# A change to a kernel

A Trainium2 kernel in raw Bass. Each change is traced through the code before it is run; then its result is given, and at the end why.

## The inputs

From the reference program:

~~~python
kernel_name = 'mk_cond_seq_d1_seqx_r8_8a38e0'
_drawn_inputs = setup_inputs
def setup_inputs(seed: int=0):
    np.random.seed(seed)
    _w = jnp.asarray
    def _rec_inputs():
        import jax
        import jax.numpy as jnp
        _rk = jax.random.key(seed)
        x = 7.22e-05 + 1 * jax.random.normal(jax.random.fold_in(_rk, 1), (128, 32, 128), jnp.float32)
        _lenS = 32 - jax.random.randint(jax.random.fold_in(_rk, 7), (128,), 0, max(1, 32 // 4) + 1, jnp.int32)
        _lenS2 = 32 - jax.random.randint(jax.random.fold_in(_rk, 8), (128,), 0, max(1, 32 // 4) + 1, jnp.int32)
        cond_1024 = 0.0061147 + 1.02565 * jax.random.normal(jax.random.fold_in(_rk, 11), (128, 128), jnp.float32)
        return (x, cond_1024)
    x, cond_1024 = _rec_inputs()
    def _L0_cond_setup():
        import jax, jax.numpy as jnp
        import numpy as np
        B, L, D, NH, MLP = (4, 256, 128, 16, 512)
        KD = D // NH
        EPS = 1e-05
        def layer_norm(x, scale=None):
            mu = jnp.mean(x, axis=-1, keepdims=True)
            var = jnp.var(x, axis=-1, keepdims=True)
            y = (x - mu) * jax.lax.rsqrt(var + EPS)
            return y * scale if scale is not None else y
        def rotary_pos_emb(x):
            dim, seq = (x.shape[-1], x.shape[-2])
            inv_freqs = 10000.0 ** (-jnp.arange(0, dim, 2, dtype=jnp.float32) / dim)
            grid = jnp.arange(seq, dtype=jnp.float32)[:, None] * inv_freqs[None, :]
            sin = jnp.repeat(jnp.sin(grid), 2, axis=-1)
            cos = jnp.repeat(jnp.cos(grid), 2, axis=-1)
            x1, x2 = (x[..., ::2], x[..., 1::2])
            xs = jnp.stack([-x2, x1], axis=-1).reshape(x.shape)
            return x * cos + xs * sin
        key = jax.random.key(seed)
        ks = jax.random.split(key, 11)
        def lin(k, fan_in, fan_out):
            return jax.random.normal(k, (fan_in, fan_out), jnp.float32) / np.sqrt(fan_in)
        return {'x': jax.random.normal(ks[0], (B, L, D), jnp.float32), 't_emb': jax.random.normal(ks[1], (B, 1, D), jnp.float32), 'w_scale': lin(ks[2], D, D), 'w_offset': lin(ks[3], D, D), 'wq': lin(ks[4], D, D), 'wk': lin(ks[5], D, D), 'wv': lin(ks[6], D, D), 'wo': lin(ks[7], D, D), 'mlp_ln_scale': jnp.ones((D,), jnp.float32), 'w1': lin(ks[8], D, MLP), 'w2': lin(ks[9], MLP, D)}
    _L0_cond_all = _L0_cond_setup()
    _L0_cond_in = {k: v for k, v in _L0_cond_all.items() if k in ('w_scale', 'w_offset', 'wq', 'wk', 'wv', 'wo', 'mlp_ln_scale', 'w1', 'w2')}
    del _L0_cond_all
    return {'x': x, 'cond_1024': cond_1024, 'L0_cond_w_scale': _L0_cond_in['w_scale'], 'L0_cond_w_offset': _L0_cond_in['w_offset'], 'L0_cond_wq': _L0_cond_in['wq'], 'L0_cond_wk': _L0_cond_in['wk'], 'L0_cond_wv': _L0_cond_in['wv'], 'L0_cond_wo': _L0_cond_in['wo'], 'L0_cond_mlp_ln_scale': _L0_cond_in['mlp_ln_scale'], 'L0_cond_w1': _L0_cond_in['w1'], 'L0_cond_w2': _L0_cond_in['w2']}
def setup_inputs(seed=0):
    import zlib
    import numpy as np
    out = dict(_drawn_inputs(seed))
    spreads = {'L0_cond_mlp_ln_scale': (1.0, 0.2)}
    factors = {}
    for name, (base, spread) in spreads.items():
        noise = np.random.default_rng([zlib.crc32(name.encode()), seed]).standard_normal(out[name].shape)
        drawn = base * np.exp(spread * noise) if base else spread * noise
        out[name] = jnp.asarray(drawn.astype(out[name].dtype))
    for name, factor in factors.items():
        out[name] = (out[name] * factor).astype(out[name].dtype)
    return out
~~~

## The kernel

This version passes the check below.

~~~python
from contextlib import ExitStack
import numpy as np
import concourse.bass as bass
from concourse import mybir
F32 = mybir.dt.float32
ALU = mybir.AluOpType
ACT = mybir.ActivationFunctionType
AX_X = mybir.AxisListType.X
P = 128
BATCH, SEQ, DIM = 128, 32, 128
HEADS = 16
HEAD_DIM = DIM // HEADS
HALF = HEAD_DIM // 2
HIDDEN = 512
CHUNKS = HIDDEN // P
EPS = 1e-5
TILE_BATCHES = P // SEQ
TILES = BATCH * SEQ // P
ST = 4
STEPS = TILES // ST
ST_TOKENS = ST * P
ST_BATCHES = ST * TILE_BATCHES
V_COLS = HEAD_DIM + 1
V_BLOCK = HEADS * V_COLS
ACT_HEADS = 7
def build(nc, x, cond, w_scale, w_offset, wqk, wv, wo, ln_scale, w1, w2, rope, head_mask, identity, out):
    ctx = ExitStack()
    with ctx:
        def sb(name, shape):
            return ctx.enter_context(nc.sbuf_tensor(name, shape, F32))
        def pb(name, cols):
            return ctx.enter_context(nc.psum_tensor(name, [P, cols], F32))
        def sem(name):
            return ctx.enter_context(nc.semaphore(name))
        x_sb = sb("x_sb", [P, TILES, DIM])
        x1_sb = sb("x1_sb", [P, TILES, DIM])
        cond_sb = sb("cond_sb", [P, DIM])
        wsc_sb = sb("wsc_sb", [P, DIM])
        wof_sb = sb("wof_sb", [P, DIM])
        wqk_sb = sb("wqk_sb", [P, 2 * DIM])
        wv_sb = sb("wv_sb", [P, DIM])
        wo_sb = sb("wo_sb", [P, DIM])
        lns_sb = sb("lns_sb", [P, 1])
        w1_sb = sb("w1_sb", [P, HIDDEN])
        w1s_sb = sb("w1s_sb", [P, HIDDEN])
        w2_sb = sb("w2_sb", [P, CHUNKS, DIM])
        rope_sb = sb("rope_sb", [P, 2, HEAD_DIM])
        mask_sb = sb("mask_sb", [P, HEADS])
        ident = sb("ident", [P, P])
        condT = sb("condT", [P, BATCH])
        scaleT = sb("scaleT", [P, BATCH])
        offT = sb("offT", [P, BATCH])
        eps_sb = sb("eps_sb", [P, TILES])
        half_neg = sb("half_neg", [P, TILES])
        stats_x = sb("stats_x", [P, TILES, 6])
        mv_x = sb("mv_x", [P, TILES, 2])
        veps_x = sb("veps_x", [P, TILES])
        rstd_x = sb("rstd_x", [P, TILES])
        stats = [sb(f"stats{u}", [P, ST, 6]) for u in range(2)]
        mv = [sb(f"mv{u}", [P, ST, 2]) for u in range(2)]
        veps = [sb(f"veps{u}", [P, ST]) for u in range(2)]
        rstd = [sb(f"rstd{u}", [P, ST]) for u in range(2)]
        xn = sb("xn", [P, ST, DIM])
        hs = sb("hs", [P, ST_TOKENS])
        hT = [sb(f"hT{u}", [P, ST_TOKENS]) for u in range(2)]
        rope_a = sb("rope_a", [P, ST * 2 * DIM])
        rope_b = sb("rope_b", [P, ST * 2 * DIM])
        qk_rot = sb("qk_rot", [P, ST * 2 * DIM])
        qT = [sb(f"qT{u}", [P, ST_TOKENS]) for u in range(2)]
        kT = sb("kT", [P, ST_TOKENS])
        k_spread = [sb(f"k_spread{u}", [P, HEADS, ST_TOKENS]) for u in range(2)]
        v_diag = [sb(f"v_diag{u}", [P, ST, TILE_BATCHES, HEADS, V_COLS]) for u in range(2)]
        neg_max = [sb(f"neg_max{u}", [P, HEADS]) for u in range(2)]
        shifted = [sb(f"shifted{u}", [P, HEADS * SEQ]) for u in range(2)]
        expd = [sb(f"expd{u}", [P, HEADS * SEQ]) for u in range(2)]
        eT = [sb(f"eT{u}", [P, HEADS * SEQ]) for u in range(2)]
        recip = sb("recip", [P, ST * HEADS])
        y_sb = sb("y_sb", [P, ST_TOKENS])
        yT = sb("yT", [P, ST_TOKENS])
        gelu = [sb(f"gelu{u}", [P, CHUNKS, ST_TOKENS]) for u in range(2)]
        bank_t = pb("bank_t", 512)
        bank_v = pb("bank_v", 512)
        bank_qk = pb("bank_qk", 1024)
        bank_log = [pb(f"bank_log{u}", 512) for u in range(2)]
        bank_pv = [pb(f"bank_pv{u}", 512) for u in range(2)]
        hidden_bank = [bank_qk[:, 0:512], bank_qk[:, 512:1024], bank_log[0][:, :], bank_log[1][:, :]]
        s_x_first = sem("x_first")
        s_x_rest = sem("x_rest")
        s_setup = sem("setup_loaded")
        s_attn_w = sem("attn_weights_loaded")
        s_mlp_w = sem("mlp_weights_loaded")
        s_half = sem("exponent_set")
        s_vzero = sem("v_diag_zeroed")
        s_vones = sem("v_diag_ones")
        s_condT_ps = sem("condT_in_psum")
        s_condT = sem("condT_ready")
        s_mod_ps = sem("modulation_in_psum")
        s_mod = sem("modulation_ready")
        s_w1s = sem("w1_scaled")
        s_stats = sem("stats_done")
        s_mv = sem("mean_var_done")
        s_veps = sem("var_eps_done")
        s_rstd = sem("rstd_ready")
        s_xn = sem("normed_ready")
        s_xnT = sem("normedT_in_psum")
        s_hs = sem("scaled_ready")
        s_hT = sem("hT_ready")
        s_qk = sem("qk_in_psum")
        s_v = sem("v_in_psum")
        s_rope = sem("rope_products_ready")
        s_rot = sem("qk_rotated")
        s_qkT = sem("qkT_in_psum")
        s_qT = sem("qT_ready")
        s_kT = sem("kT_ready")
        s_spread_a = sem("k_spread_by_act")
        s_spread_p = sem("k_spread_by_pool")
        s_vd = sem("v_diag_ready")
        s_log = sem("logits_in_psum")
        s_max = sem("max_done")
        s_shift = sem("logits_shifted")
        s_exp = sem("exp_done")
        s_eT = sem("expT_ready")
        s_pv = sem("pv_in_psum")
        s_recip = sem("recip_done")
        s_y = sem("y_normalised")
        s_yT = sem("yT_ready")
        s_wo = sem("proj_in_psum")
        s_x1 = sem("x1_ready")
        b_stats = sem("mlp_stats_done")
        b_mv = sem("mlp_mean_var_done")
        b_veps = sem("mlp_var_eps_done")
        b_rstd = sem("mlp_rstd_ready")
        b_n = sem("mlp_normed_ready")
        b_nT_ps = sem("mlp_normedT_in_psum")
        b_nT = sem("mlp_normedT_ready")
        b_h = sem("hidden_in_psum")
        b_g = sem("gelu_ready")
        b_o = sem("mlp_out_in_psum")
        b_res = sem("result_ready")
        s_store = sem("result_stored")
        x_t = x.rearrange("(t b) l d -> (b l) t d", b=TILE_BATCHES)
        out_t = out.rearrange("(t b) l d -> (b l) t d", b=TILE_BATCHES)
        block = ctx.enter_context(nc.Block())
        @block.sync
        def _(sp):
            sp.dma_start(x_sb[:, 0:ST, :], x_t[:, 0:ST, :]).then_inc(s_x_first, 16)
            sp.dma_start(ident[:, :], identity).then_inc(s_setup, 16)
            sp.dma_start(cond_sb[:, :], cond).then_inc(s_setup, 16)
            sp.dma_start(wsc_sb[:, :], w_scale).then_inc(s_setup, 16)
            sp.dma_start(wof_sb[:, :], w_offset).then_inc(s_setup, 16)
            sp.dma_start(wqk_sb[:, :], wqk).then_inc(s_attn_w, 16)
            sp.dma_start(wv_sb[:, :], wv).then_inc(s_attn_w, 16)
            sp.dma_start(rope_sb[:, :, :], rope).then_inc(s_attn_w, 16)
            sp.dma_start(mask_sb[:, :], head_mask).then_inc(s_attn_w, 16)
            sp.dma_start(wo_sb[:, :], wo).then_inc(s_attn_w, 16)
            sp.dma_start(x_sb[:, ST:TILES, :], x_t[:, ST:TILES, :]).then_inc(s_x_rest, 16)
            sp.dma_start(w1_sb[:, :], w1).then_inc(s_mlp_w, 16)
            sp.dma_start(lns_sb[:, :], ln_scale).then_inc(s_mlp_w, 16)
            sp.dma_start(w2_sb[:, :, :], w2.rearrange("(c p) n -> p c n", p=P)).then_inc(s_mlp_w, 16)
            with sp.Fori(0, STEPS) as g:
                sp.wait_ge(b_res, g + 1)
                sp.dma_start(out_t[:, bass.ds(ST * g, ST), :],
                             x1_sb[:, bass.ds(ST * g, ST), :]).then_inc(s_store, 16)
            sp.wait_ge(s_store, 16 * STEPS)
        @block.vector
        def _(dve):
            def x_statistics(m0, m1, count):
                tiles = range(ST * m0, ST * m1)
                for t in tiles:
                    last = nc.vector.bn_stats(stats_x[:, t, :], x_sb[:, t, :])
                last.then_inc(s_stats, 1)
                dve.wait_ge(s_stats, count)
                for t in tiles:
                    last = nc.vector.bn_aggr(mv_x[:, t, :], stats_x[:, t, :])
                last.then_inc(s_mv, 1)
            def normalise(m):
                dve.wait_ge(s_xnT, m)
                for t in range(ST):
                    k = ST * m + t
                    last = nc.vector.tensor_scalar(xn[:, t, :], x_sb[:, k, :], mv_x[:, bass.ds(k, 1), 0],
                                                   rstd_x[:, bass.ds(k, 1)], ALU.subtract, ALU.mult)
                last.then_inc(s_xn, 1)
            def modulate(m):
                dve.wait_ge(s_xnT, m + 1)
                dve.wait_ge(s_hT, m)
                nc.vector.tensor_tensor(
                    hs[:, :].rearrange("p (b l) -> p b l", l=SEQ),
                    bank_t[:, :].rearrange("p (b l) -> p b l", l=SEQ),
                    scaleT[:, bass.ds(ST_BATCHES * m, ST_BATCHES)].unsqueeze(2).to_broadcast([P, ST_BATCHES, SEQ]),
                    ALU.mult).then_inc(s_hs, 1)
            rope_n = ST * 2 * HEADS
            rope_src = bank_qk[:, :].rearrange("p (n d) -> p n d", d=HEAD_DIM)
            def rotate_cos(m):
                dve.wait_ge(s_qk, m + 1)
                dve.wait_ge(s_rot, m)
                nc.vector.tensor_tensor(rope_a[:, :].rearrange("p (n d) -> p n d", d=HEAD_DIM), rope_src,
                                        rope_sb[:, 0:1, :].to_broadcast([P, rope_n, HEAD_DIM]), ALU.mult)
            def rotate_sin(m):
                b = rope_b[:, :].rearrange("p (n d) -> p n d", d=HEAD_DIM)
                nc.vector.tensor_tensor(b[:, :, 0:HALF], rope_src[:, :, HALF:HEAD_DIM],
                                        rope_sb[:, 1:2, 0:HALF].to_broadcast([P, rope_n, HALF]), ALU.mult)
                nc.vector.tensor_tensor(b[:, :, HALF:HEAD_DIM], rope_src[:, :, 0:HALF],
                                        rope_sb[:, 1:2, HALF:HEAD_DIM].to_broadcast([P, rope_n, HALF]),
                                        ALU.mult).then_inc(s_rope, 1)
            def shift(m, t):
                src = bank_log[t % 2][:, :].rearrange("p (h k) -> p h k", k=SEQ)
                dve.wait_ge(s_log, ST * m + t + 1)
                nc.vector.tensor_reduce(neg_max[t % 2][:, :], src, axis=AX_X, op=ALU.max,
                                        negate=True).then_inc(s_max, 1)
                if t >= 2:
                    dve.wait_ge(s_exp, ST * m + t - 1)
                else:
                    dve.wait_ge(s_exp, ST * m)
                dve.wait_ge(s_max, ST * m + t + 1)
                nc.vector.tensor_tensor(shifted[t % 2][:, :].rearrange("p (h k) -> p h k", k=SEQ), src,
                                        neg_max[t % 2][:, :].unsqueeze(2).to_broadcast([P, HEADS, SEQ]),
                                        ALU.add).then_inc(s_shift, 1)
            def transpose_exp(m, t):
                dve.wait_ge(s_exp, ST * m + t + 1)
                if t >= 2:
                    dve.wait_ge(s_pv, ST * m + t - 1)
                else:
                    dve.wait_ge(s_pv, ST * m)
                nc.vector.transpose(eT[t % 2][:, :], expd[t % 2][:, :]).then_inc(s_eT, 1)
            def divide(m, pair):
                n = 2 * TILE_BATCHES * 4
                src = bank_pv[pair][:, 0:n * V_COLS].rearrange("p (n c) -> p n c", c=V_COLS)
                rec = recip[:, n * pair:n * (pair + 1)]
                dve.wait_ge(s_pv, ST * m + 2 * pair + 2)
                nc.vector.reciprocal(rec.unsqueeze(2), src[:, :, HEAD_DIM:V_COLS]).then_inc(s_recip, 1)
                dve.wait_ge(s_recip, 2 * m + pair + 1)
                nc.vector.tensor_tensor(
                    y_sb[:, 2 * P * pair:2 * P * (pair + 1)].rearrange("p (n d) -> p n d", d=HEAD_DIM),
                    src[:, :, 0:HEAD_DIM], rec.unsqueeze(2).to_broadcast([P, n, HEAD_DIM]),
                    ALU.mult).then_inc(s_y, 1)
            def transpose_y(m):
                dve.wait_ge(s_y, 2 * m + 2)
                nc.vector.transpose(yT[:, :], y_sb[:, :]).then_inc(s_yT, 1)
            def residual(m):
                dve.wait_ge(s_wo, m + 1)
                nc.vector.tensor_tensor(x1_sb[:, bass.ds(ST * m, ST), :],
                                        bank_t[:, :].rearrange("p (t d) -> p t d", d=DIM),
                                        x_sb[:, bass.ds(ST * m, ST), :], ALU.add).then_inc(s_x1, 1)
            def body(m, behind, ahead2, ahead3):
                shift(m, 0)
                if ahead3:
                    normalise(m + 3)
                transpose_exp(m, 0)
                shift(m, 1)
                if behind:
                    divide(m - 1, 1)
                    transpose_y(m - 1)
                transpose_exp(m, 1)
                shift(m, 2)
                if ahead3:
                    modulate(m + 3)
                if ahead2:
                    rotate_cos(m + 2)
                transpose_exp(m, 2)
                shift(m, 3)
                if ahead2:
                    rotate_sin(m + 2)
                if behind:
                    residual(m - 1)
                divide(m, 0)
                transpose_exp(m, 3)
            nc.vector.memset(eps_sb[:, :], EPS).then_inc(s_half, 1)
            nc.vector.memset(half_neg[:, :], -0.5).then_inc(s_half, 1)
            dve.wait_ge(s_x_first, 16)
            x_statistics(0, 1, 1)
            for u in range(2):
                nc.vector.memset(v_diag[u][:, :, :, :, :], 0.0).then_inc(s_vzero, 1)
            dve.wait_ge(s_rstd, 1)
            normalise(0)
            dve.wait_ge(s_condT_ps, 1)
            nc.vector.tensor_copy(condT[:, :], bank_pv[0][:, 0:BATCH]).then_inc(s_condT, 1)
            dve.wait_ge(s_vzero, 2)
            for u in range(2):
                for b in range(TILE_BATCHES):
                    last = nc.vector.memset(
                        v_diag[u][SEQ * b:SEQ * (b + 1), :, b, :, HEAD_DIM:V_COLS], 1.0)
            last.then_inc(s_vones, 1)
            dve.wait_ge(s_mod_ps, 2)
            nc.vector.tensor_copy(scaleT[:, :], bank_pv[0][:, 0:BATCH]).then_inc(s_mod, 1)
            nc.vector.tensor_copy(offT[:, :], bank_pv[0][:, BATCH:2 * BATCH]).then_inc(s_mod, 1)
            dve.wait_ge(s_mod, 2)
            modulate(0)
            dve.wait_ge(s_x_rest, 16)
            x_statistics(1, 3, 2)
            dve.wait_ge(s_attn_w, 80)
            rotate_cos(0)
            rotate_sin(0)
            dve.wait_ge(s_rstd, 2)
            normalise(1)
            modulate(1)
            normalise(2)
            rotate_cos(1)
            rotate_sin(1)
            modulate(2)
            x_statistics(3, STEPS, 3)
            dve.wait_ge(s_rstd, 3)
            body(0, False, True, True)
            with dve.Fori(0, 2) as i:
                for u in range(2):
                    body(2 * i + 1 + u, True, True, True)
            body(STEPS - 3, True, True, False)
            body(STEPS - 2, True, False, False)
            body(STEPS - 1, True, False, False)
            divide(STEPS - 1, 1)
            transpose_y(STEPS - 1)
            residual(STEPS - 1)
            def norm_stats(g, u):
                for t in range(ST):
                    last = nc.vector.bn_stats(stats[u][:, t, :], x1_sb[:, ST * g + t, :])
                last.then_inc(b_stats, 1)
            def norm_aggregate(u):
                for t in range(ST):
                    last = nc.vector.bn_aggr(mv[u][:, t, :], stats[u][:, t, :])
                last.then_inc(b_mv, 1)
            def mlp_normalise(g, u):
                dve.wait_ge(b_rstd, g + 1)
                dve.wait_ge(b_nT_ps, g)
                for t in range(ST):
                    last = nc.vector.tensor_scalar(xn[:, t, :], x1_sb[:, ST * g + t, :], mv[u][:, t, 0:1],
                                                   rstd[u][:, t:t + 1], ALU.subtract, ALU.mult)
                last.then_inc(b_n, 1)
            def mlp_norm(g, u):
                norm_stats(g, u)
                dve.wait_ge(b_stats, g + 1)
                norm_aggregate(u)
                mlp_normalise(g, u)
            def mlp_residual(g, u):
                dve.wait_ge(b_o, g + 1)
                nc.vector.tensor_tensor(x1_sb[:, bass.ds(ST * g, ST), :], bank_pv[u][:, :].rearrange("p (t d) -> p t d", d=DIM),
                                        x1_sb[:, bass.ds(ST * g, ST), :], ALU.add).then_inc(b_res, 1)
            dve.wait_ge(s_mlp_w, 48)
            nc.vector.tensor_scalar(w1s_sb[:, :], w1_sb[:, :], lns_sb[:, 0:1], None, ALU.mult).then_inc(s_w1s, 1)
            dve.wait_ge(s_x1, STEPS)
            for g in range(3):
                mlp_norm(g, g % 2)
            norm_stats(3, 1)
            dve.wait_ge(b_stats, 4)
            norm_aggregate(1)
            with dve.Fori(0, STEPS // 2 - 2) as i:
                for u in range(2):
                    g = 2 * i + u
                    norm_stats(g + 4, u)
                    dve.wait_ge(b_stats, g + 5)
                    mlp_residual(g, u)
                    norm_aggregate(u)
                    mlp_normalise(g + 3, 1 - u)
            mlp_normalise(STEPS - 1, 1)
            for g in range(STEPS - 4, STEPS):
                mlp_residual(g, g % 2)
        @block.gpsimd
        def _(pool):
            def x_inv_sigma(m0, m1, count):
                k = slice(ST * m0, ST * m1)
                pool.wait_ge(s_mv, count)
                nc.gpsimd.tensor_tensor(veps_x[:, k].unsqueeze(2), mv_x[:, k, 1:2], eps_sb[:, k].unsqueeze(2),
                                        ALU.add).then_inc(s_veps, 1)
                pool.wait_ge(s_veps, count)
                nc.gpsimd.tensor_tensor(rstd_x[:, k], veps_x[:, k], half_neg[:, k], ALU.pow).then_inc(s_rstd, 1)
            def inv_sigma(g, u):
                pool.wait_ge(b_mv, g + 1)
                nc.gpsimd.tensor_tensor(veps[u][:, :].unsqueeze(2), mv[u][:, :, 1:2], eps_sb[:, 0:ST].unsqueeze(2),
                                        ALU.add).then_inc(b_veps, 1)
                pool.wait_ge(b_veps, g + 1)
                nc.gpsimd.tensor_tensor(rstd[u][:, :], veps[u][:, :], half_neg[:, 0:ST], ALU.pow).then_inc(b_rstd, 1)
            def add_offset(m, u, reuse):
                pool.wait_ge(s_hs, m + 1)
                if reuse:
                    pool.wait_ge(s_v, m - 1)
                nc.gpsimd.tensor_tensor(
                    hT[u][:, :].rearrange("p (b l) -> p b l", l=SEQ),
                    hs[:, :].rearrange("p (b l) -> p b l", l=SEQ),
                    offT[:, bass.ds(ST_BATCHES * m, ST_BATCHES)].unsqueeze(2).to_broadcast([P, ST_BATCHES, SEQ]),
                    ALU.add).then_inc(s_hT, 1)
            def rotate_add(m):
                pool.wait_ge(s_rope, m + 1)
                pool.wait_ge(s_qkT, m)
                nc.gpsimd.tensor_tensor(qk_rot[:, :], rope_a[:, :], rope_b[:, :], ALU.add).then_inc(s_rot, 1)
            def spread(m, u, reuse):
                pool.wait_ge(s_kT, m + 1)
                if reuse:
                    pool.wait_ge(s_log, ST * (m - 1))
                nc.gpsimd.tensor_tensor(k_spread[u][:, ACT_HEADS, :], kT[:, :],
                                        mask_sb[:, ACT_HEADS:ACT_HEADS + 1].to_broadcast([P, ST_TOKENS]), ALU.mult)
                for h in range(ACT_HEADS + 1, HEADS):
                    last = nc.gpsimd.tensor_scalar(k_spread[u][:, h, :], kT[:, :], mask_sb[:, h:h + 1], 0.0,
                                                   ALU.mult, ALU.add)
                last.then_inc(s_spread_p, 1)
            def body(m, u, reuse, ahead2, ahead3):
                rotate_add(m + 1)
                spread(m + 1, 1 - u, reuse)
                if ahead3:
                    add_offset(m + 3, 1 - u, True)
            pool.wait_ge(s_half, 2)
            x_inv_sigma(0, 1, 1)
            pool.wait_ge(s_mod, 2)
            add_offset(0, 0, False)
            x_inv_sigma(1, 3, 2)
            rotate_add(0)
            add_offset(1, 1, False)
            pool.wait_ge(s_attn_w, 80)
            spread(0, 0, False)
            add_offset(2, 0, True)
            x_inv_sigma(3, STEPS, 3)
            body(0, 0, False, True, True)
            with pool.Fori(0, 2) as i:
                for u in range(2):
                    body(2 * i + 1 + u, 1 - u, True, True, True)
            body(STEPS - 3, 1, True, True, False)
            body(STEPS - 2, 0, True, False, False)
            with pool.Fori(0, STEPS // 2) as i:
                for u in range(2):
                    inv_sigma(2 * i + u, u)
        @block.scalar
        def _(act):
            def place_v(m, u, reuse):
                act.wait_ge(s_v, m + 1)
                if reuse:
                    act.wait_ge(s_pv, ST * (m - 1))
                for b in range(TILE_BATCHES):
                    rows = slice(SEQ * b, SEQ * (b + 1))
                    last = nc.scalar.activation(
                        v_diag[u][rows, :, b, :, 0:HEAD_DIM],
                        bank_v[rows, :].rearrange("p (t h d) -> p t h d", h=HEADS, d=HEAD_DIM), ACT.Copy)
                last.then_inc(s_vd, 1)
            def evict_qkT(m, u, reuse):
                act.wait_ge(s_qkT, m + 1)
                if reuse:
                    act.wait_ge(s_log, ST * (m - 1))
                nc.scalar.activation(qT[u][:, :], bank_qk[:, 0:512], ACT.Copy,
                                     scale=float(DIM) ** -0.5).then_inc(s_qT, 1)
                act.wait_ge(s_spread_p, m)
                act.wait_ge(s_spread_a, m)
                nc.scalar.activation(kT[:, :], bank_qk[:, 512:1024], ACT.Copy).then_inc(s_kT, 1)
            def spread(m, u, first, last_head):
                if first == 0:
                    act.wait_ge(s_kT, m + 1)
                for h in range(first, last_head):
                    last = nc.scalar.activation(k_spread[u][:, h, :], kT[:, :], ACT.Copy,
                                                scale=mask_sb[:, h:h + 1])
                if last_head == ACT_HEADS:
                    last.then_inc(s_spread_a, 1)
            def exponentiate(m, t):
                act.wait_ge(s_shift, ST * m + t + 1)
                if t >= 2:
                    act.wait_ge(s_eT, ST * m + t - 1)
                else:
                    act.wait_ge(s_eT, ST * m)
                nc.scalar.activation(expd[t % 2][:, :], shifted[t % 2][:, :], ACT.Exp).then_inc(s_exp, 1)
            act.wait_ge(s_vones, 1)
            place_v(0, 0, False)
            act.wait_ge(s_attn_w, 80)
            evict_qkT(0, 0, False)
            spread(0, 0, 0, ACT_HEADS)
            def body(m, u, reuse):
                evict_qkT(m + 1, 1 - u, reuse)
                exponentiate(m, 0)
                spread(m + 1, 1 - u, 0, 3)
                exponentiate(m, 1)
                place_v(m + 1, 1 - u, reuse)
                exponentiate(m, 2)
                spread(m + 1, 1 - u, 3, ACT_HEADS)
                exponentiate(m, 3)
            body(0, 0, False)
            with act.Fori(0, 2) as i:
                for u in range(2):
                    body(2 * i + 1 + u, 1 - u, True)
            body(STEPS - 3, 1, True)
            body(STEPS - 2, 0, True)
            for t in range(ST):
                exponentiate(STEPS - 1, t)
            def evict_nT(g):
                act.wait_ge(b_nT_ps, g + 1)
                act.wait_ge(b_h, CHUNKS * g)
                nc.scalar.activation(hT[0][:, :], bank_t[:, :], ACT.Copy).then_inc(b_nT, 1)
            def gelus(g, u, reuse):
                for c in range(CHUNKS):
                    act.wait_ge(b_h, CHUNKS * g + c + 1)
                    if reuse and c == 0:
                        act.wait_ge(b_o, g - 1)
                    nc.scalar.activation(gelu[u][:, c, :], hidden_bank[c], ACT.Gelu_apprx_tanh).then_inc(b_g, 1)
            act.wait_ge(s_v, STEPS)
            evict_nT(0)
            gelus(0, 0, False)
            evict_nT(1)
            gelus(1, 1, False)
            with act.Fori(1, STEPS // 2) as i:
                for u in range(2):
                    evict_nT(2 * i + u)
                    gelus(2 * i + u, u, True)
        @block.tensor
        def _(pe):
            def transpose_norm(m):
                pe.wait_ge(s_xn, m + 1)
                pe.wait_ge(s_hs, m)
                for t in range(ST):
                    last = nc.tensor.transpose(bank_t[:, P * t:P * (t + 1)], xn[:, t, :], ident[:, :])
                last.then_inc(s_xnT, 1)
            def project_qk(m, u):
                pe.wait_ge(s_hT, m + 1)
                pe.wait_ge(s_kT, m)
                pe.wait_ge(s_qT, m)
                for t in range(ST):
                    last = nc.tensor.matmul(bank_qk[:, 2 * DIM * t:2 * DIM * (t + 1)], hT[u][:, P * t:P * (t + 1)],
                                            wqk_sb[:, :], start=True, stop=True)
                last.then_inc(s_qk, 1)
            def project_v(m, u):
                pe.wait_ge(s_vd, m)
                for t in range(ST):
                    last = nc.tensor.matmul(bank_v[:, DIM * t:DIM * (t + 1)], hT[u][:, P * t:P * (t + 1)],
                                            wv_sb[:, :], start=True, stop=True)
                last.then_inc(s_v, 1)
            def transpose_qk(m):
                pe.wait_ge(s_rot, m + 1)
                for j in range(2):
                    for t in range(ST):
                        c = 2 * DIM * t + DIM * j
                        last = nc.tensor.transpose(bank_qk[:, 512 * j + P * t:512 * j + P * (t + 1)],
                                                   qk_rot[:, c:c + DIM], ident[:, :])
                last.then_inc(s_qkT, 1)
            def logits(m, u, t):
                if t == 0:
                    pe.wait_ge(s_qT, m + 1)
                    pe.wait_ge(s_spread_a, m + 1)
                    pe.wait_ge(s_spread_p, m + 1)
                if t >= 2:
                    pe.wait_ge(s_shift, ST * m + t - 1)
                else:
                    pe.wait_ge(s_shift, ST * m)
                for b in range(TILE_BATCHES):
                    c = P * t + SEQ * b
                    last = nc.tensor.matmul(bank_log[t % 2][SEQ * b:SEQ * (b + 1), :], qT[u][:, c:c + SEQ],
                                            k_spread[u][:, :, c:c + SEQ], start=True, stop=True)
                last.then_inc(s_log, 1)
            def first_y(m):
                return 0 if isinstance(m, int) and m == 0 else 2 * m - 1
            def weigh(m, u, t):
                if t == 0:
                    pe.wait_ge(s_vd, m + 1)
                    pe.wait_ge(s_y, first_y(m))
                if t == 2:
                    pe.wait_ge(s_y, 2 * m)
                pe.wait_ge(s_eT, ST * m + t + 1)
                for g in range(4):
                    for j in range(4):
                        h = 4 * j + g
                        base = (t % 2) * TILE_BATCHES * 4 * V_COLS
                        dst = bank_pv[t // 2][SEQ * j:SEQ * (j + 1), base:base + TILE_BATCHES * 4 * V_COLS]
                        dst = dst.rearrange("p (b g c) -> p b g c", b=TILE_BATCHES, g=4)[:, :, g, :]
                        last = nc.tensor.matmul(dst, eT[t % 2][:, SEQ * h:SEQ * (h + 1)],
                                                v_diag[u][:, t, :, h, :], start=True, stop=True)
                last.then_inc(s_pv, 1)
            def project_out(m, ahead):
                pe.wait_ge(s_yT, m + 1)
                if ahead:
                    pe.wait_ge(s_hs, m + 5)
                else:
                    pe.wait_ge(s_x1, m)
                for t in range(ST):
                    last = nc.tensor.matmul(bank_t[:, DIM * t:DIM * (t + 1)], yT[:, P * t:P * (t + 1)],
                                            wo_sb[:, :], start=True, stop=True)
                last.then_inc(s_wo, 1)
            def body(m, u, behind, ahead1, ahead2, ahead3):
                logits(m, u, 1)
                if ahead1:
                    transpose_qk(m + 1)
                if behind:
                    weigh(m - 1, 1 - u, 3)
                logits(m, u, 2)
                if ahead3:
                    transpose_norm(m + 3)
                weigh(m, u, 0)
                if ahead2:
                    project_qk(m + 2, u)
                logits(m, u, 3)
                weigh(m, u, 1)
                if ahead2:
                    project_v(m + 2, u)
                if behind:
                    project_out(m - 1, ahead3)
                if ahead1:
                    logits(m + 1, 1 - u, 0)
                weigh(m, u, 2)
            pe.wait_ge(s_setup, 64)
            nc.tensor.transpose(bank_pv[0][:, 0:BATCH], cond_sb[:, :], ident[:, :]).then_inc(s_condT_ps, 1)
            pe.wait_ge(s_condT, 1)
            nc.tensor.matmul(bank_pv[0][:, 0:BATCH], wsc_sb[:, :], condT[:, :], start=True,
                             stop=True).then_inc(s_mod_ps, 1)
            nc.tensor.matmul(bank_pv[0][:, BATCH:2 * BATCH], wof_sb[:, :], condT[:, :], start=True,
                             stop=True).then_inc(s_mod_ps, 1)
            transpose_norm(0)
            pe.wait_ge(s_attn_w, 80)
            project_qk(0, 0)
            project_v(0, 0)
            transpose_norm(1)
            transpose_qk(0)
            transpose_norm(2)
            project_qk(1, 1)
            project_v(1, 1)
            logits(0, 0, 0)
            body(0, 0, False, True, True, True)
            with pe.Fori(0, 2) as i:
                for u in range(2):
                    body(2 * i + 1 + u, 1 - u, True, True, True, True)
            body(STEPS - 3, 1, True, True, True, False)
            body(STEPS - 2, 0, True, True, False, False)
            body(STEPS - 1, 1, True, False, False, False)
            weigh(STEPS - 1, 1, 3)
            project_out(STEPS - 1, False)
            def transpose_mlp_norm(g):
                pe.wait_ge(b_n, g + 1)
                pe.wait_ge(b_nT, g)
                for t in range(ST):
                    last = nc.tensor.transpose(bank_t[:, P * t:P * (t + 1)], xn[:, t, :], ident[:, :])
                last.then_inc(b_nT_ps, 1)
            def hidden(g):
                pe.wait_ge(b_nT, g + 1)
                for c in range(CHUNKS):
                    pe.wait_ge(b_g, CHUNKS * g)
                    nc.tensor.matmul(hidden_bank[c], w1s_sb[:, P * c:P * (c + 1)], hT[0][:, :], start=True,
                                     stop=True).then_inc(b_h, 1)
            def down(g, u, reuse):
                pe.wait_ge(b_g, CHUNKS * (g + 1))
                if reuse:
                    pe.wait_ge(b_res, g - 1)
                for t in range(ST):
                    for c in range(CHUNKS):
                        last = nc.tensor.matmul(bank_pv[u][:, DIM * t:DIM * (t + 1)],
                                                gelu[u][:, c, P * t:P * (t + 1)], w2_sb[:, c, :],
                                                start=(c == 0), stop=(c == CHUNKS - 1))
                last.then_inc(b_o, 1)
            pe.wait_ge(s_mlp_w, 48)
            pe.wait_ge(s_w1s, 1)
            transpose_mlp_norm(0)
            hidden(0)
            transpose_mlp_norm(1)
            for g in range(2):
                hidden(g + 1)
                transpose_mlp_norm(g + 2)
                down(g, g, False)
            with pe.Fori(1, STEPS // 2 - 1) as i:
                for u in range(2):
                    g = 2 * i + u
                    hidden(g + 1)
                    transpose_mlp_norm(g + 2)
                    down(g, u, True)
            hidden(STEPS - 1)
            down(STEPS - 2, 0, True)
            down(STEPS - 1, 1, True)
def _constants():
    freq = 10000.0 ** (-np.arange(0, HEAD_DIM, 2, dtype=np.float32) / HEAD_DIM)
    grid = (np.arange(P, dtype=np.float32) % SEQ)[:, None] * freq[None, :].astype(np.float32)
    cos, sin = np.cos(grid).astype(np.float32), np.sin(grid).astype(np.float32)
    rope = np.stack([np.concatenate([cos, cos], 1), np.concatenate([-sin, sin], 1)], 1)
    mask = (np.arange(P)[:, None] // HEAD_DIM == np.arange(HEADS)[None, :]).astype(np.float32)
    return np.ascontiguousarray(rope, np.float32), mask, np.eye(P, dtype=np.float32)
def kernel(**inputs):
    import concourse.bacc as bacc
    from concourse.bass_utils import run_bass_kernel_spmd as run
    pre = "L0_cond_"
    order = np.concatenate([h * HEAD_DIM + np.concatenate([np.arange(0, HEAD_DIM, 2), np.arange(1, HEAD_DIM, 2)])
                            for h in range(HEADS)])
    wq, wk = (np.asarray(inputs[pre + n])[:, order] for n in ("wq", "wk"))
    rope, mask, eye = _constants()
    arrays = {
        "x_in": np.asarray(inputs["x"]),
        "cond_in": np.asarray(inputs["cond_1024"]),
        "w_scale_in": np.asarray(inputs[pre + "w_scale"]),
        "w_offset_in": np.asarray(inputs[pre + "w_offset"]),
        "wqk_in": np.concatenate([wq, wk], 1),
        "wv_in": np.asarray(inputs[pre + "wv"]),
        "wo_in": np.asarray(inputs[pre + "wo"]),
        "ln_scale_in": np.asarray(inputs[pre + "mlp_ln_scale"]).reshape(DIM, 1),
        "w1_in": np.asarray(inputs[pre + "w1"]),
        "w2_in": np.asarray(inputs[pre + "w2"]),
        "rope_in": rope,
        "head_mask_in": mask,
        "identity_in": eye,
    }
    arrays = {n: np.ascontiguousarray(a) for n, a in arrays.items()}
    nc = bacc.Bacc("TRN2", target_bir_lowering=False, num_devices=1)
    args = [nc.dram_tensor(n, a.shape, mybir.dt.from_np(a.dtype), kind="ExternalInput").ap() for n, a in arrays.items()]
    out = nc.dram_tensor("block_out", (BATCH, SEQ, DIM), F32, kind="ExternalOutput").ap()
    build(nc, *args, out)
    r = run(nc, [arrays], core_ids=[0])
    return r.results[0]["block_out"]
~~~

## The check

Each version is built for the chip and then run in the instruction-level simulator with its race detector on. The run must end, and the outputs must be finite and agree with the reference within bounds. A version can fail by a data race, a semaphore race, a deadlock, NaN or inf, wrong values, a read of memory that it has not written, or a refusal by the build. The simulator fills memory that was never written with NaN and refuses most reads of bytes that still belong to an earlier tile.

## Change 1, to the kernel above

~~~diff
--- before.py
+++ after.py
@@ -56,6 +56,7 @@
         mv_x = sb("mv_x", [P, TILES, 2])
         veps_x = sb("veps_x", [P, TILES])
         rstd_x = sb("rstd_x", [P, TILES])
+        shift_x = sb("shift_x", [P, TILES])
         stats = [sb(f"stats{u}", [P, ST, 6]) for u in range(2)]
         mv = [sb(f"mv{u}", [P, ST, 2]) for u in range(2)]
         veps = [sb(f"veps{u}", [P, ST]) for u in range(2)]
@@ -101,6 +102,7 @@
         s_mv = sem("mean_var_done")
         s_veps = sem("var_eps_done")
         s_rstd = sem("rstd_ready")
+        s_nshift = sem("norm_shift_ready")
         s_xn = sem("normed_ready")
         s_xnT = sem("normedT_in_psum")
         s_hs = sem("scaled_ready")
@@ -173,13 +175,11 @@
                 for t in tiles:
                     last = nc.vector.bn_aggr(mv_x[:, t, :], stats_x[:, t, :])
                 last.then_inc(s_mv, 1)
-            def normalise(m):
-                dve.wait_ge(s_xnT, m)
-                for t in range(ST):
-                    k = ST * m + t
-                    last = nc.vector.tensor_scalar(xn[:, t, :], x_sb[:, k, :], mv_x[:, bass.ds(k, 1), 0],
-                                                   rstd_x[:, bass.ds(k, 1)], ALU.subtract, ALU.mult)
-                last.then_inc(s_xn, 1)
+            def x_shift(m0, m1, count):
+                k = slice(ST * m0, ST * m1)
+                dve.wait_ge(s_rstd, count)
+                nc.vector.scalar_tensor_tensor(shift_x[:, k].unsqueeze(2), mv_x[:, k, 0:1], -1.0,
+                                               rstd_x[:, k].unsqueeze(2), ALU.mult, ALU.mult).then_inc(s_nshift, 1)
             def modulate(m):
                 dve.wait_ge(s_xnT, m + 1)
                 dve.wait_ge(s_hT, m)
@@ -243,8 +243,6 @@
                                         x_sb[:, bass.ds(ST * m, ST), :], ALU.add).then_inc(s_x1, 1)
             def body(m, behind, ahead2, ahead3):
                 shift(m, 0)
-                if ahead3:
-                    normalise(m + 3)
                 transpose_exp(m, 0)
                 shift(m, 1)
                 if behind:
@@ -268,10 +266,6 @@
             nc.vector.memset(half_neg[:, :], -0.5).then_inc(s_half, 1)
             dve.wait_ge(s_x_first, 16)
             x_statistics(0, 1, 1)
-            for u in range(2):
-                nc.vector.memset(v_diag[u][:, :, :, :, :], 0.0).then_inc(s_vzero, 1)
-            dve.wait_ge(s_rstd, 1)
-            normalise(0)
             dve.wait_ge(s_condT_ps, 1)
             nc.vector.tensor_copy(condT[:, :], bank_pv[0][:, 0:BATCH]).then_inc(s_condT, 1)
             dve.wait_ge(s_vzero, 2)
@@ -280,6 +274,7 @@
                     last = nc.vector.memset(
                         v_diag[u][SEQ * b:SEQ * (b + 1), :, b, :, HEAD_DIM:V_COLS], 1.0)
             last.then_inc(s_vones, 1)
+            x_shift(0, 1, 1)
             dve.wait_ge(s_mod_ps, 2)
             nc.vector.tensor_copy(scaleT[:, :], bank_pv[0][:, 0:BATCH]).then_inc(s_mod, 1)
             nc.vector.tensor_copy(offT[:, :], bank_pv[0][:, BATCH:2 * BATCH]).then_inc(s_mod, 1)
@@ -290,16 +285,16 @@
             dve.wait_ge(s_attn_w, 80)
             rotate_cos(0)
             rotate_sin(0)
-            dve.wait_ge(s_rstd, 2)
-            normalise(1)
+            x_shift(1, 3, 2)
+            x_statistics(3, 5, 3)
             modulate(1)
-            normalise(2)
+            x_shift(3, 5, 3)
             rotate_cos(1)
             rotate_sin(1)
             modulate(2)
-            x_statistics(3, STEPS, 3)
-            dve.wait_ge(s_rstd, 3)
+            x_statistics(5, STEPS, 4)
             body(0, False, True, True)
+            x_shift(5, STEPS, 4)
             with dve.Fori(0, 2) as i:
                 for u in range(2):
                     body(2 * i + 1 + u, True, True, True)
@@ -395,18 +390,23 @@
                 spread(m + 1, 1 - u, reuse)
                 if ahead3:
                     add_offset(m + 3, 1 - u, True)
+            for u in range(2):
+                nc.gpsimd.memset(v_diag[u][:, :, :, :, :], 0.0).then_inc(s_vzero, 1)
             pool.wait_ge(s_half, 2)
             x_inv_sigma(0, 1, 1)
             pool.wait_ge(s_mod, 2)
             add_offset(0, 0, False)
             x_inv_sigma(1, 3, 2)
             rotate_add(0)
+            x_inv_sigma(3, 5, 3)
+            pool.wait_ge(s_attn_w, 80)
             add_offset(1, 1, False)
-            pool.wait_ge(s_attn_w, 80)
             spread(0, 0, False)
             add_offset(2, 0, True)
-            x_inv_sigma(3, STEPS, 3)
-            body(0, 0, False, True, True)
+            rotate_add(1)
+            x_inv_sigma(5, STEPS, 4)
+            spread(1, 1, False)
+            add_offset(3, 1, True)
             with pool.Fori(0, 2) as i:
                 for u in range(2):
                     body(2 * i + 1 + u, 1 - u, True, True, True)
@@ -417,6 +417,13 @@
                     inv_sigma(2 * i + u, u)
         @block.scalar
         def _(act):
+            def normalise(m):
+                act.wait_ge(s_xnT, m)
+                for t in range(ST):
+                    k = ST * m + t
+                    last = nc.scalar.activation(xn[:, t, :], x_sb[:, k, :], ACT.Identity,
+                                                bias=shift_x[:, bass.ds(k, 1)], scale=rstd_x[:, bass.ds(k, 1)])
+                last.then_inc(s_xn, 1)
             def place_v(m, u, reuse):
                 act.wait_ge(s_v, m + 1)
                 if reuse:
@@ -451,26 +458,35 @@
                 else:
                     act.wait_ge(s_eT, ST * m)
                 nc.scalar.activation(expd[t % 2][:, :], shifted[t % 2][:, :], ACT.Exp).then_inc(s_exp, 1)
+            act.wait_ge(s_nshift, 1)
+            normalise(0)
             act.wait_ge(s_vones, 1)
             place_v(0, 0, False)
+            act.wait_ge(s_nshift, 2)
+            normalise(1)
             act.wait_ge(s_attn_w, 80)
             evict_qkT(0, 0, False)
+            normalise(2)
             spread(0, 0, 0, ACT_HEADS)
-            def body(m, u, reuse):
+            def body(m, u, reuse, ahead3):
                 evict_qkT(m + 1, 1 - u, reuse)
                 exponentiate(m, 0)
+                if ahead3:
+                    normalise(m + 3)
                 spread(m + 1, 1 - u, 0, 3)
                 exponentiate(m, 1)
                 place_v(m + 1, 1 - u, reuse)
                 exponentiate(m, 2)
                 spread(m + 1, 1 - u, 3, ACT_HEADS)
                 exponentiate(m, 3)
-            body(0, 0, False)
+            act.wait_ge(s_nshift, 3)
+            body(0, 0, False, True)
+            act.wait_ge(s_nshift, 4)
             with act.Fori(0, 2) as i:
                 for u in range(2):
-                    body(2 * i + 1 + u, 1 - u, True)
-            body(STEPS - 3, 1, True)
-            body(STEPS - 2, 0, True)
+                    body(2 * i + 1 + u, 1 - u, True, True)
+            body(STEPS - 3, 1, True, False)
+            body(STEPS - 2, 0, True, False)
             for t in range(ST):
                 exponentiate(STEPS - 1, t)
             def evict_nT(g):
@@ -494,9 +510,11 @@
                     gelus(2 * i + u, u, True)
         @block.tensor
         def _(pe):
-            def transpose_norm(m):
+            def transpose_norm(m, projected):
                 pe.wait_ge(s_xn, m + 1)
                 pe.wait_ge(s_hs, m)
+                if projected:
+                    pe.wait_ge(s_shift, ST * (m - 3))
                 for t in range(ST):
                     last = nc.tensor.transpose(bank_t[:, P * t:P * (t + 1)], xn[:, t, :], ident[:, :])
                 last.then_inc(s_xnT, 1)
@@ -572,7 +590,7 @@
                     weigh(m - 1, 1 - u, 3)
                 logits(m, u, 2)
                 if ahead3:
-                    transpose_norm(m + 3)
+                    transpose_norm(m + 3, behind)
                 weigh(m, u, 0)
                 if ahead2:
                     project_qk(m + 2, u)
@@ -592,13 +610,13 @@
                              stop=True).then_inc(s_mod_ps, 1)
             nc.tensor.matmul(bank_pv[0][:, BATCH:2 * BATCH], wof_sb[:, :], condT[:, :], start=True,
                              stop=True).then_inc(s_mod_ps, 1)
-            transpose_norm(0)
+            transpose_norm(0, False)
             pe.wait_ge(s_attn_w, 80)
             project_qk(0, 0)
             project_v(0, 0)
-            transpose_norm(1)
+            transpose_norm(1, False)
             transpose_qk(0)
-            transpose_norm(2)
+            transpose_norm(2, False)
             project_qk(1, 1)
             project_v(1, 1)
             logits(0, 0, 0)
~~~

### Trace

1. Diff inventory, in order.
- Adds `shift_x` [P, 32] and semaphore `s_nshift`.
- Removes the DVE `normalise`. Adds `x_shift`, which reads `mv_x` and `rstd_x` and writes `shift_x`.
- DVE `body` loses `normalise(m + 3)`.
- DVE prologue: loses the `v_diag` zero memsets, `wait_ge(s_rstd, 1)` and `normalise(0)`, and gains `x_shift(0, 1, 1)`.
- DVE statistics are split into four groups: 0-1, 1-3, 3-5, 5-8. `x_shift(5, STEPS, 4)` follows `body(0)`.
- Pool: takes the memsets (`s_vzero`), has four `x_inv_sigma` calls, and unrolls `body(0)` with sigma group 4 inside it.
- ACT: gains `normalise` (`ACT.Identity`, writing `xn`, `s_xn`), placed after `exponentiate(m, 0)`, and waits on `s_nshift` 1 to 4.
- PE: `transpose_norm` gains `projected` and a wait on `s_shift` (`bank_t`).

2. Operands. TILES = 4096/128 = 32 and STEPS = 8. `scalar_tensor_tensor` receives `mv_x[:, k, 0:1]` and `rstd_x[:, k].unsqueeze(2)`, both [P, n, 1] and equal to the output shape. It computes (mean * -1) * rstd. Both SBUF inputs start at partition 0, so the different-quadrant hang does not arise. The activation computes func(scale*x + bias), as the Trainium skill's "ScalarE: Activation LUTs" states, with [128,1] pointer operands allowed. The result x*rstd - mean*rstd equals the old formula. Register offsets in the bias and scale operands are new on ACT; the skill says nothing against them, and whether the builder accepts them is not shown. `shift_x` adds 128 bytes per partition; the larger tensors come to roughly 180 KiB, well below 208.

3. First-use chain for `xn`. Who writes `shift_x` and `rstd_x` before ACT reads them? Group 1: DVE `last.then_inc(s_mv, 1)`, Pool `s_rstd` = 1, DVE `x_shift` waits `s_rstd` 1 and raises `s_nshift` to 1, ACT waits 1. `x_sb` tiles 0-3 arrive under `s_x_first`, awaited by DVE before the statistics, so the chain carries that to ACT. Group 2 (tiles 4-11) has `s_x_rest` in front. Normalise 1 and 2 follow `s_nshift` 2. Normalise 3 uses tiles 12-15, inside group 3 (12-19), after `s_nshift` 3. Normalise 4 to 7 follow `s_nshift` 4. All reads are covered.

4. `mv_x` read back on DVE: same-engine order is not enough for a read after write. `x_shift` waits `s_rstd` = count, and Pool raised that only after `pool.wait_ge(s_mv, count)`. The aggregates have therefore completed. `s_stats` counts run 1, 2, 3, 4, each awaited before the next group.

5. `v_diag` zeroing on Pool. DVE `dve.wait_ge(s_vzero, 2)` stands before the ones. Both increments come from Pool and 2 is the total. ACT's `place_v(0)` waits `s_vones`. Pool's memsets have no wait, so they cannot block.

6. Prologue deadlock check.
- DVE: `x_statistics(0,1,1)`, `condT`, ones, `x_shift` 1, modulation copies, `modulate(0)`.
- PE: `transpose_norm(0)` needs `s_xn` 1, which ACT gives after `s_nshift` 1.
- Pool `add_offset(0)` gives `s_hT` 1, PE projects, DVE rotates, and Pool does sigma 2 and then `rotate_add(0)`.
- DVE `x_shift(1,3,2)` needs `s_rstd` 2; Pool issues it before `rotate_add(0)`. DVE then issues `x_statistics(3,5,3)` before `modulate(1)`, so Pool's sigma 3 before `add_offset(1)` is fed.
- ACT `normalise(1)` waits `s_xnT` 1. PE `transpose_norm(1)` precedes `transpose_qk(0)`. ACT `evict_qkT(0)` follows, then `normalise(2)` with `s_xnT` 2.
- PE `transpose_norm(2)` needs `s_hs` 2 from `modulate(1)`, which needs `s_xnT` 2 and `s_hT` 1. All are available.
- `project_qk(1)` needs `s_hT` 2, from Pool's `add_offset(1)`. `rotate_cos(1)` gets `s_qk` 2, and Pool's `rotate_add(1)` comes after `add_offset(2)`.
- Does `add_offset(2)` before `rotate_add(1)` block? It needs `s_hs` 3 from `modulate(2)`, which needs `s_xnT` 3 and `s_hT` 2 only, and follows `rotate_sin(1)` on DVE. That finishes.

7. `body(0)`. ACT waits `s_nshift` 3 (issued before `rotate_cos(1)`). `evict_qkT(1)` needs `s_qkT` 2 from PE's `transpose_qk(1)` and `s_spread_p` 1. `exponentiate(0,0)` needs `s_shift` 1. `normalise(3)` needs `s_xnT` 3, already there. PE `transpose_norm(3, False)` gets `s_xn` 4 and `s_hs` 3. DVE `modulate(3)` gets `s_xnT` 4 and `s_hT` 3. Pool sigma 4 needs `s_mv` 4, issued before DVE's `body(0)`. `spread(1)` then feeds `logits(1, 1, 0)`.

8. ACT waits `s_nshift` 4, raised only after DVE's whole `body(0)`. Does DVE `body(0)` need ACT work past that wait? Its largest needs are `s_exp` 4, from ACT's `exponentiate(0,3)` before the wait, and `s_qk` 3, which needs `s_kT` 2, also before it. No cycle is formed.

9. Removed order on `bank_t`. The old `s_xn` came from DVE in `body(m)`, after `residual(m-2)` had read `bank_t`. Now `transpose_norm(m+3, True)` waits `s_shift` 4m. That value is raised by `shift(m-1, 3)`, which DVE issues before `residual(m-2)` in `body(m-1)`. Taken alone, this wait leaves the overwrite unordered: for m = 2, `s_shift` 8 can precede `residual(0)`.

10. The preceding PE lines decide it. `logits(m, u, 2)` waits `s_shift` 4m+1, raised by `shift(m, 0)`, which comes after `residual(m-2)`; DVE is strict FIFO by the skill's "TensorE: Matmul & The Clock Gate" page. Also `weigh(m-1, 1-u, 3)` waits `s_eT` 4m, from `transpose_exp(m-1, 3)`, issued after that residual. For m = 2 these are `s_shift` 9 and `s_eT` 8, after `residual(0)`. For m = 4, 17 and 16, after `residual(2)`. For m = 1 no residual has run, and `s_hs` 4 covers `modulate(3)`. PE passes those waits before it reaches the transposes, so overwrite and bank conflict are closed.

11. `xn` reuse. ACT `normalise(m+3)` waits `s_xnT` m+3, so the transposes of the previous group have read it. In the MLP, DVE writes `xn` after its `modulate(7)` waited `s_xnT` 8, and PE raised that after `s_xn` 8, so the ACT writes are ordered too.

12. Steady trip, m = 3. PE `transpose_norm(6)` needs `s_xn` 7. ACT reaches it through `evict_qkT(4)` (`s_qkT` 5, earlier in the PE body; `s_spread_p` 4, already used by `logits(3, ., 0)`) and `exponentiate(3,0)` (`s_shift` 13, `s_eT` 12, both independent of the new transpose). The last normalise is 7, in m = 4; bodies 5 and 6 pass False. PE `project_out(4, False)` waits `s_x1` 4, and `bank_t` modulate 7 was covered by `s_hs` 8 in `project_out(3, True)`.

13. Other orders that `s_xn` might have carried: `bank_log` has `s_shift`, `bank_pv` has `s_y`, `bank_qk` has `s_rot`, and `yT` has `s_wo` inside `residual`. Each keeps its explicit wait.

14. Weighing. The riskiest access is the `bank_t` overwrite against `residual(m-2)`. The added `s_shift` wait is too weak alone, but `pe.wait_ge(s_shift, ST * m + t - 1)` in `logits(m, u, 2)` closes it. What remains is builder acceptance of register-addressed bias and scale on ACT. The version is expected to pass.

Verdict before the run: it passes the check (chance of passing: 88 in 100).

### Result

The version passed the check.

## Why change 1 passed

A near version failed with a data race:

~~~text
RaceCondition: Serialization hazard (Pool instruction with Q7 core 2 writing SBUF partitions 32-47 then Pool instruction with Q7 core 0 writing SBUF partitions 32-47): the earlier instruction is Pool instruction #9 and engine Pool is only synchronized with Pool instructions through #8 when the current instruction issues; two Q7 cores both reading, or both writing, the same 16 SBUF partitions at the same time can corrupt data and hang the Pool engine (seen on trn2 hardware). Make the Pool engine wait for the earlier instruction's completion before it issues the current one.
Earlier instruction:
[cut]
~~~

From that version to this one:

~~~diff
--- before.py
+++ after.py
@@ -269,4 +269,10 @@
             dve.wait_ge(s_condT_ps, 1)
             nc.vector.tensor_copy(condT[:, :], bank_pv[0][:, 0:BATCH]).then_inc(s_condT, 1)
+            dve.wait_ge(s_vzero, 2)
+            for u in range(2):
+                for b in range(TILE_BATCHES):
+                    last = nc.vector.memset(
+                        v_diag[u][SEQ * b:SEQ * (b + 1), :, b, :, HEAD_DIM:V_COLS], 1.0)
+            last.then_inc(s_vones, 1)
             x_shift(0, 1, 1)
             dve.wait_ge(s_mod_ps, 2)
@@ -389,10 +395,4 @@
             pool.wait_ge(s_half, 2)
             x_inv_sigma(0, 1, 1)
-            pool.wait_ge(s_vzero, 2)
-            for u in range(2):
-                for b in range(TILE_BATCHES):
-                    last = nc.gpsimd.memset(
-                        v_diag[u][SEQ * b:SEQ * (b + 1), :, b, :, HEAD_DIM:V_COLS], 1.0)
-            last.then_inc(s_vones, 1)
             pool.wait_ge(s_mod, 2)
             add_offset(0, 0, False)
~~~

The easiest place to break was the setting of ones in `v_diag`, because Pool now does the zeroing. In this version `nc.vector.memset(v_diag[u][SEQ * b:SEQ * (b + 1), ...], 1.0)` stays on DVE behind `dve.wait_ge(s_vzero, 2)`. Every Pool operand therefore starts at partition 0, and each Q7 core keeps the same 16 partitions from one instruction to the next.

The near version issued those memsets on Pool after `x_inv_sigma(0, 1, 1)`. At `b = 1` the operand starts at partition 32, so core 0 serves partitions 32-47, which core 2 serves in a start-0 instruction. Its `pool.wait_ge(s_vzero, 2)` covered the zeroing only. The unsynchronised earlier writer is the `ALU.pow` into `rstd_x`: Pool waits for the add before it through `s_veps` but never for its `s_rstd`, and the ones memset at `b = 0` reaches only partitions 0-31. The message forbids two cores writing the same 16 partitions at once, even where the tensors differ. That rule comes from the message; counting cores from the start partition is settled.

The other risk, `bank_t` overwritten before `residual(m-2)` has read it, is closed by `pe.wait_ge(s_shift, ST * m + t - 1)` in `logits(m, u, 2)`. A build without that wait is not run.

On a chip. No chip run of this version is shown, and a pass in the simulator leaves that open.

The trace in hindsight. The forecast was right. Step 10 closed the `bank_t` order: for m = 2 the PE waits are `s_shift` 9 and `s_eT` 8, both raised after `residual(0)`; for m = 4 they are 17 and 16, after `residual(2)`. Step 5 found the line that orders ones after zeros, but looked only at bytes and counts, and did not ask which Q7 core serves which partitions on Pool. That was the risk the near version met. The doubt left open in steps 2 and 14, register-addressed `bias` and `scale` on ACT, is settled for the build and the simulator by the pass.

To carry over. When work moves to or from Pool, compare the start partitions of the Pool instructions where no wait covers the earlier one's completion (a wait that stands between them but covers only older instructions does not count): if they differ, and different Q7 cores would both read or both write the same 16 partitions, Pool needs a wait for the earlier one's completion or an explicit drain, even when the two write different tensors.
